# Reordering of the prologue: first-quads weight chain, constant-term matmuls, second batch slice's demodulation, and engine choice for one input difference

A Trainium2 kernel in Tile, reviewed for correctness before it was run.

## The reference

~~~python
import numpy as np
import jax
import jax.numpy as jnp
def _softmax(x, axis=-1):
    return jax.nn.softmax(x, axis=axis)
def _gelu(x):
    return jax.nn.gelu(x, approximate=True)
def _silu(x):
    return jax.nn.silu(x)
def _sigmoid(x):
    return jax.nn.sigmoid(x)
def _layernorm(x, axis=-1, eps=1e-05):
    m = jnp.mean(x, axis=axis, keepdims=True)
    v = jnp.var(x, axis=axis, keepdims=True)
    return (x - m) / jnp.sqrt(v + eps)
def _scatter_add(tgt, idx, src, axis=0):
    return tgt.at[idx].add(src)
def _segment_sum(src, seg, n):
    return jax.ops.segment_sum(src, seg, n)
kernel_name = 'mk_cond_resid_d1_seqx_r4_586c96'
def setup_inputs(seed: int=0):
    np.random.seed(seed)
    _w = jnp.asarray
    def _rec_inputs():
        import jax
        import jax.numpy as jnp
        _rk = jax.random.key(seed)
        x = -0.0003929 + 0.9999 * jax.random.normal(jax.random.fold_in(_rk, 1), (128, 64, 1024), jnp.float32)
        _lenS = 64 - jax.random.randint(jax.random.fold_in(_rk, 7), (128,), 0, max(1, 64 // 4) + 1, jnp.int32)
        _lenS2 = 64 - jax.random.randint(jax.random.fold_in(_rk, 8), (128,), 0, max(1, 64 // 4) + 1, jnp.int32)
        cond_512 = 0.00782532 + 1.00527 * jax.random.normal(jax.random.fold_in(_rk, 11), (128, 128), jnp.float32)
        return (x, cond_512)
    x, cond_512 = _rec_inputs()
    def _L0_cond_setup():
        import jax, jax.numpy as jnp
        from jax import lax
        import numpy as np
        CIN, COUT, K, STYLE_DIM = (64, 64, 3, 128)
        N_LAYERS = 4
        TYPES = ('same', 'upsample', 'same', 'downsample')
        SCALE = 1.0 / float(np.sqrt(CIN * K ** 2))
        EPS = 1e-08
        _BK = np.array([1.0, 3.0, 3.0, 1.0], dtype=np.float32)
        BLUR_K = _BK / _BK.sum()
        def _blur(x, kern, pad):
            B, C, _ = x.shape
            xp = jnp.pad(x, ((0, 0), (0, 0), (pad[0], pad[1])))
            w = jnp.broadcast_to(kern.astype(x.dtype)[None, None, :], (C, 1, kern.shape[0]))
            return lax.conv_general_dilated(xp, w, (1,), 'VALID', feature_group_count=C, dimension_numbers=('NCH', 'OIH', 'NCH'))
        def _conv_same(x, w):
            p = (K - 1) // 2
            return lax.conv_general_dilated(x[None], w, (1,), [(p, p)], dimension_numbers=('NCH', 'OIH', 'NCH'))[0]
        def _conv_down(x, w):
            return lax.conv_general_dilated(x[None], w, (2,), 'VALID', dimension_numbers=('NCH', 'OIH', 'NCH'))[0]
        def _conv_up(x, w_t):
            return lax.conv_transpose(x[None], w_t, (2,), 'VALID', dimension_numbers=('NCH', 'IOH', 'NCH'), transpose_kernel=True)[0]
        def _layer(x, style, w, b, mw, mb, typ):
            s = style @ mw.T + mb
            weight = SCALE * w * s[:, None, :, None]
            demod = lax.rsqrt(jnp.sum(weight * weight, axis=(2, 3)) + EPS)
            weight = weight * demod[:, :, None, None]
            blur_k = jnp.asarray(BLUR_K)
            if typ == 'same':
                out = jax.vmap(_conv_same)(x, weight) + b[None, :, None]
            elif typ == 'upsample':
                out = jax.vmap(_conv_up)(x, weight.transpose(0, 2, 1, 3)) + b[None, :, None]
                out = _blur(out, 2.0 * blur_k, (1, 1))
            elif typ == 'downsample':
                xb = _blur(x, blur_k, (2, 2))
                out = jax.vmap(_conv_down)(xb, weight) + b[None, :, None]
            else:
                raise NotImplementedError(typ)
            return out
        key = jax.random.key(seed)
        ks = jax.random.split(key, 6)
        B, L = (16, 1024)
        return {'x': jax.random.normal(ks[0], (B, CIN, L), dtype=jnp.float32), 'style': jax.random.normal(ks[1], (B, STYLE_DIM), dtype=jnp.float32), 'weights': jax.random.normal(ks[2], (N_LAYERS, COUT, CIN, K), dtype=jnp.float32), 'biases': jax.random.normal(ks[3], (N_LAYERS, COUT), dtype=jnp.float32) * 0.1, 'mod_w': jax.random.normal(ks[4], (N_LAYERS, CIN, STYLE_DIM), dtype=jnp.float32) / np.sqrt(STYLE_DIM), 'mod_b': 1.0 + 0.1 * jax.random.normal(ks[5], (N_LAYERS, CIN), dtype=jnp.float32)}
    _L0_cond_all = _L0_cond_setup()
    _L0_cond_in = {k: v for k, v in _L0_cond_all.items() if k in ('weights', 'biases', 'mod_w', 'mod_b')}
    del _L0_cond_all
    return {'x': x, 'cond_512': cond_512, 'L0_cond_weights': _L0_cond_in['weights'], 'L0_cond_biases': _L0_cond_in['biases'], 'L0_cond_mod_w': _L0_cond_in['mod_w'], 'L0_cond_mod_b': _L0_cond_in['mod_b']}
def reference(x, cond_512, L0_cond_weights, L0_cond_biases, L0_cond_mod_w, L0_cond_mod_b):
    import jax
    import jax.numpy as jnp
    def _L0_cond_ref(x, style, weights, biases, mod_w, mod_b):
        import jax, jax.numpy as jnp
        from jax import lax
        import numpy as np
        CIN, COUT, K, STYLE_DIM = (64, 64, 3, 128)
        N_LAYERS = 4
        TYPES = ('same', 'upsample', 'same', 'downsample')
        SCALE = 1.0 / float(np.sqrt(CIN * K ** 2))
        EPS = 1e-08
        _BK = np.array([1.0, 3.0, 3.0, 1.0], dtype=np.float32)
        BLUR_K = _BK / _BK.sum()
        def _blur(x, kern, pad):
            B, C, _ = x.shape
            xp = jnp.pad(x, ((0, 0), (0, 0), (pad[0], pad[1])))
            w = jnp.broadcast_to(kern.astype(x.dtype)[None, None, :], (C, 1, kern.shape[0]))
            return lax.conv_general_dilated(xp, w, (1,), 'VALID', feature_group_count=C, dimension_numbers=('NCH', 'OIH', 'NCH'))
        def _conv_same(x, w):
            p = (K - 1) // 2
            return lax.conv_general_dilated(x[None], w, (1,), [(p, p)], dimension_numbers=('NCH', 'OIH', 'NCH'))[0]
        def _conv_down(x, w):
            return lax.conv_general_dilated(x[None], w, (2,), 'VALID', dimension_numbers=('NCH', 'OIH', 'NCH'))[0]
        def _conv_up(x, w_t):
            return lax.conv_transpose(x[None], w_t, (2,), 'VALID', dimension_numbers=('NCH', 'IOH', 'NCH'), transpose_kernel=True)[0]
        def _layer(x, style, w, b, mw, mb, typ):
            s = style @ mw.T + mb
            weight = SCALE * w * s[:, None, :, None]
            demod = lax.rsqrt(jnp.sum(weight * weight, axis=(2, 3)) + EPS)
            weight = weight * demod[:, :, None, None]
            blur_k = jnp.asarray(BLUR_K)
            if typ == 'same':
                out = jax.vmap(_conv_same)(x, weight) + b[None, :, None]
            elif typ == 'upsample':
                out = jax.vmap(_conv_up)(x, weight.transpose(0, 2, 1, 3)) + b[None, :, None]
                out = _blur(out, 2.0 * blur_k, (1, 1))
            elif typ == 'downsample':
                xb = _blur(x, blur_k, (2, 2))
                out = jax.vmap(_conv_down)(xb, weight) + b[None, :, None]
            else:
                raise NotImplementedError(typ)
            return out
        out = x
        for i, typ in enumerate(TYPES):
            out = _layer(out, style, weights[i], biases[i], mod_w[i], mod_b[i], typ)
        return out
    x = x + _L0_cond_ref(x, cond_512, L0_cond_weights, L0_cond_biases, L0_cond_mod_w, L0_cond_mod_b)
    return x
_drawn_inputs = setup_inputs
def setup_inputs(seed=0):
    import zlib
    import numpy as np
    out = dict(_drawn_inputs(seed))
    spreads = {}
    factors = {}
    for name, (base, spread) in spreads.items():
        noise = np.random.default_rng([zlib.crc32(name.encode()), seed]).standard_normal(out[name].shape)
        drawn = base * np.exp(spread * noise) if base else spread * noise
        out[name] = jnp.asarray(drawn.astype(out[name].dtype))
    for name, factor in factors.items():
        out[name] = (out[name] * factor).astype(out[name].dtype)
    return out
~~~

## The kernel before

This version passed the check below.

~~~python
from contextlib import ExitStack
import concourse.bass as bass
import concourse.tile as tile
from concourse import mybir
from concourse._compat import with_exitstack
F32 = mybir.dt.float32
AF = mybir.ActivationFunctionType
ALU = mybir.AluOpType
PSUM = bass.MemoryType.PSUM
NL = 4
C = 64
K = 3
EPS = 1e-8
SCALE = 1.0 / float((C * K**2) ** 0.5)
BLUR2 = [x / 32.0 for x in (1.0, 6.0, 15.0, 20.0, 15.0, 6.0, 1.0)]
@with_exitstack
def kernel_body(
    ctx: ExitStack,
    tc: tile.TileContext,
    x: bass.AP,
    x_ends: bass.AP,
    params_s: bass.AP,
    params_io: bass.AP,
    params_oi: bass.AP,
    out: bass.AP,
):
    nc = tc.nc
    B, _, L = x.shape
    P = 128
    NP = B // 2
    NQ = B // 4
    H = L // 2
    HB = B // 2
    NT = 9
    T, Bo = slice(0, C), slice(C, P)
    HALF = (T, Bo)
    nc_v, nc_a, nc_g = nc.vector, nc.scalar, nc.gpsimd
    ctx.enter_context(tc.manual_schedule())
    const = ctx.enter_context(tc.tile_pool(name="const", bufs=1))
    setup = ctx.enter_context(tc.tile_pool(name="setup", bufs=2))
    wd_pool = ctx.enter_context(tc.tile_pool(name="wd_pool", bufs=4))
    s_pool = ctx.enter_context(tc.tile_pool(name="s_pool", bufs=4))
    r_pool = ctx.enter_context(tc.tile_pool(name="r_pool", bufs=4))
    wf_pool = ctx.enter_context(tc.tile_pool(name="wf_pool", bufs=3))
    tpool = ctx.enter_context(tc.tile_pool(name="tpool", bufs=4))
    mpool = ctx.enter_context(tc.tile_pool(name="mpool", bufs=2))
    gpool = ctx.enter_context(tc.tile_pool(name="gpool", bufs=2))
    opool = ctx.enter_context(tc.tile_pool(name="opool", bufs=4))
    ps_conv = ctx.enter_context(tc.tile_pool(name="ps_conv", bufs=2, space=PSUM))
    ps_w = ctx.enter_context(tc.tile_pool(name="ps_w", bufs=1, space=PSUM))
    ps_y = ctx.enter_context(tc.tile_pool(name="ps_y", bufs=1, space=PSUM))
    NM = NL * C
    par_s = const.tile([P, NM + B + 2 * NL], F32, name="par_s")
    par_io = const.tile([P, (NL + 1) * K * C], F32, name="par_io")
    par_oi = const.tile([P, NL * K * C + C], F32, name="par_oi")
    nc.sync.dma_start(par_s, params_s)
    nc.scalar.dma_start(par_io[T], params_io)
    nc.sync.dma_start(par_io[Bo], params_io)
    for rows in HALF:
        nc.sync.dma_start(par_oi[rows], params_oi)
    mwT = par_s[:, :NM].rearrange("s (l c) -> s l c", l=NL)
    styT = par_s[:, NM : NM + B]
    mb = par_s[:, NM + B : NM + B + NL]
    bb = par_s[:, NM + B + NL :]
    wio = par_io[:, : NL * K * C].rearrange("i (l k o) -> i l k o", l=NL, k=K)
    w1r = par_io[:, NL * K * C :].rearrange("i (k o) -> i k o", k=K)
    woi = par_oi[:, : NL * K * C].rearrange("o (l k i) -> o l k i", l=NL, k=K)
    idn = par_oi[:, NL * K * C :]
    NX = 6
    Xs = [const.tile([P, L + 4], F32, name=f"X{i}") for i in range(NX)]
    def load(p):
        if p < NP:
            src = x[2 * p : 2 * p + 2].rearrange("s c l -> (s c) l")
            nc.sync.dma_start(Xs[p % NX][:, 1 : L + 1], src)
    one = const.tile([P, 1], F32, name="one")
    eps = const.tile([P, 1], F32, name="eps")
    Z = const.tile([P, 512], F32, name="Z")
    E = const.tile([P, NT, C], F32, name="E")
    nc_v.memset(one, 1.0)
    nc_v.memset(Z, 0.0)
    nc_v.memset(E, 0.0)
    nc_v.memset(eps, EPS)
    nc_a.activation(one, one, AF.Sqrt)
    for X in Xs:
        nc_g.memset(X[:, 0:1], 0.0)
        nc_g.memset(X[:, L + 1 : L + 4], 0.0)
    for p in range(NX):
        load(p)
    Xe = const.tile([P, B, 8], F32, name="Xe")
    def unit(pool, name):
        if pool is ps_w:
            return [pool.tile([P, 512], F32, tag=f"u{r}", name=f"{name}_{r}") for r in range(2)]
        t = pool.tile([P, 2, 512], F32, tag="u", name=name)
        return [t[:, r, :] for r in range(2)]
    NB = 170
    Y = ps_y.tile([P, 2, 512], F32, name="Y")
    Yv = Y[:, :, : 2 * NB].rearrange("c s (i j) -> c s i j", i=2)
    def zeros_to_y(sets, n):
        for i in range(sets):
            rows = HALF[i % 2]
            for cols in HALF:
                nc.tensor.matmul(
                    Y[cols, i % 2, :n], Z[rows, :C], Z[rows, :n], start=True, stop=True
                )
    sc, ssq, var, dm, nw = (
        const.tile([P, NL, B], F32, name=n) for n in ("sc", "ssq", "var", "dm", "nw")
    )
    wsq = const.tile([P, NL, K, C], F32, name="wsq")
    q2 = const.tile([P, NL, C], F32, name="q2")
    mbs = const.tile([P, NL], F32, name="mbs")
    def by_layer(ps, bs):
        n = bs.stop - bs.start
        return ps[:, : NL * n].rearrange("c (l b) -> c l b", l=NL)
    def mod_matmul(bs, ps):
        for l in range(NL):
            for cols in HALF:
                nc.tensor.matmul(
                    by_layer(ps, bs)[cols, l], mwT[:, l], styT[:, bs], start=True, stop=True
                )
    def mod_scale(bs, src):
        m = mbs[:, :, None].to_broadcast([P, NL, bs.stop - bs.start])
        nc_v.scalar_tensor_tensor(
            sc[:, :, bs], by_layer(src, bs), SCALE, m, op0=ALU.mult, op1=ALU.add
        )
        nc_v.tensor_mul(ssq[:, :, bs], sc[:, :, bs], sc[:, :, bs])
    def var_matmul(bs, ps):
        for l in range(NL):
            for cols in HALF:
                nc.tensor.matmul(
                    by_layer(ps, bs)[cols, l], q2[T, l, :], ssq[T, l, bs], start=True, stop=True
                )
    def var_root(bs, src):
        nc_a.activation(nw[:, :, bs], by_layer(src, bs), AF.Sqrt, bias=eps)
        nc_v.tensor_scalar(var[:, :, bs], by_layer(src, bs), EPS, None, op0=ALU.add)
    def var_inverse(bs, ls=slice(0, NL)):
        nc_v.reciprocal(dm[:, ls, bs], nw[:, ls, bs])
    d2 = const.tile([P, 16], F32, name="d2")
    n2 = const.tile([P, 16], F32, name="n2")
    def newton(v, y, n):
        nc_v.tensor_mul(n, y, v)
        nc_v.scalar_tensor_tensor(n, n, -0.5, y, op0=ALU.mult, op1=ALU.mult)
        nc_v.scalar_tensor_tensor(y, n, 1.5, y, op0=ALU.add, op1=ALU.mult)
    def first_inverse(bs):
        nc_v.reciprocal(d2, nw[:, 2, bs])
        newton(var[:, 2, bs], d2, n2)
    def var_newton(bs):
        newton(var[:, :, bs], dm[:, :, bs], nw[:, :, bs])
    ALT, ODD, DOWN = slice(0, 4, 2), slice(1, 4, 2), (slice(3, 4), slice(1, 2))
    tA, tB, tC, t0, t02, t3 = (
        const.tile([P, NQ, 2], F32, name=n) for n in ("tA", "tB", "tC", "t0", "t02", "t3")
    )
    def table(eng, t, bs, upper, lower, src, mul):
        qs = slice(bs.start // 4, bs.stop // 4)
        for rows, sel in ((T, upper), (Bo, lower)):
            sel = sel if isinstance(sel, tuple) else (sel,)
            n = 2 // len(sel)
            for i, s in enumerate(sel):
                v = src.rearrange("c (q s) -> c q s", s=4)[rows, :, s]
                dst = t[rows, qs, n * i : n * (i + 1)]
                if isinstance(mul, float):
                    eng.tensor_scalar_mul(dst, v, mul)
                else:
                    m = mul.rearrange("c (q s) -> c q s", s=4)[rows, :, s]
                    eng.tensor_mul(dst, v, m)
    def table_A(bs, d):
        table(nc_v, tA, bs, slice(0, 4, 3), slice(1, 3), sc[:, 3, bs], d)
    def tables_s(bs):
        table(nc_g, tB, bs, ALT, DOWN, sc[:, 2, bs], sc[:, 1, bs])
        table(nc_g, t0, bs, ALT, ODD, sc[:, 0, bs], 1.0)
        table(nc_g, t02, bs, ALT, ODD, sc[:, 0, bs], 2.0)
    def tables_d(bs):
        first, last = slice(0, 2), slice(2, 4)
        table(nc_g, tC, bs, first, last, dm[:, 1, bs], dm[:, 0, bs])
        table(nc_g, t3, bs, ALT, ODD, dm[:, 3, bs], var[:, 3, bs])
    def tables(bs):
        table_A(bs, dm[:, 2, bs])
        tables_s(bs)
        tables_d(bs)
    def blur(i, j):
        for b in range(i, j):
            dst = E[:, b : b + K, :]
            nc_v.scalar_tensor_tensor(dst, w1r, BLUR2[b], dst, op0=ALU.mult, op1=ALU.add)
    w3 = wio[:, 3]
    Wq = {}
    chain = {}
    def scaled_copy(eng, dst, src, f):
        if eng is nc_a:
            nc_a.activation(dst, src, AF.Copy, scale=f)
        else:
            eng.tensor_scalar(dst, src, f, None, op0=ALU.mult)
    def scale3(q, engs=(nc_a, nc_a)):
        wd = []
        for j in range(2):
            t = wd_pool.tile([P, K * C], F32, tag="wd", name=f"wd{q}_{j}")
            scaled_copy(
                engs[j], t, w3.rearrange("c k o -> c (k o)"), tA[:, q, j : j + 1]
            )
            wd.append(t)
        chain[q] = wd
    def stage1(q, pool=None, engs=(nc_a, nc_a), between=None):
        wd = chain[q]
        ps = unit(pool or ps_w, f"psS{q}")
        for k in range(K):
            for r, rows in enumerate(HALF):
                for c, cols in enumerate(HALF):
                    src = wd[c if r == 0 else 1 - c]
                    nc.tensor.matmul(
                        ps[r][cols, k * C : (k + K) * C],
                        woi[rows, 2, k, :],
                        src[rows, :],
                        start=(k == 0),
                        stop=(k == K - 1),
                        skip_group_check=True,
                    )
        if between:
            between()
        st = []
        for r in range(2):
            t = s_pool.tile([P, 5, C], F32, tag="S", name=f"S{q}_{r}")
            scaled_copy(
                engs[r], t.rearrange("c a o -> c (a o)"), ps[r][:, : 5 * C], tB[:, q, r : r + 1]
            )
            st.append(t)
        chain[q] = st
        return ps
    def stage2(q, pool=None, engs=(nc_a, nc_a), between=None):
        st = chain[q]
        ps = unit(pool or ps_w, f"psR{q}")
        for n, e in enumerate((-2, -1, 0, 1, 2, 3, 4, 5, 6)):
            if e % 2 == 0:
                a, lo, m = slice(0, 5, 2), e // 2 + 1, 3
            else:
                a, lo, m = slice(1, 4, 2), (e + 3) // 2, 2
            for r, rows in enumerate(HALF):
                for c, cols in enumerate(HALF):
                    src = st[c if r == 0 else 1 - c]
                    nc.tensor.matmul(
                        ps[r][cols, lo * C : (lo + m) * C],
                        E[rows, e + 2, :],
                        src[rows, a, :],
                        start=(n == 0),
                        stop=(n == 8),
                        skip_group_check=True,
                    )
        if between:
            between()
        rt = []
        for r in range(2):
            t = r_pool.tile([P, 7, C], F32, tag="R", name=f"R{q}_{r}")
            scaled_copy(
                engs[r], t.rearrange("c t o -> c (t o)"), ps[r][:, : 7 * C], tC[:, q, r : r + 1]
            )
            rt.append(t)
        chain[q] = rt
        return ps
    def stage3(q, part, pool=None, engs=(nc_a, nc_a)):
        rt = chain[q]
        ps = unit(pool or ps_w, f"psW{q}_{part}")
        if part == 0:
            Wq[q] = (
                wf_pool.tile([P, 2, NT, C], F32, tag="Wf", name=f"Wf{q}"),
                wf_pool.tile([P, 3, 2, K, C], F32, tag="H", name=f"H{q}"),
            )
        W = Wq[q][0]
        t_lo, t_hi = ((0, 5), (5, 9))[part]
        order = (0, 1, 2) if part == 0 else (2, 1, 0)
        for k in order:
            lo, hi = max(t_lo, k), min(t_hi, 7 + k)
            for r, rows in enumerate(HALF):
                for c, cols in enumerate(HALF):
                    nc.tensor.matmul(
                        ps[r][cols, (lo - t_lo) * C : (hi - t_lo) * C],
                        woi[rows, 0, k, :],
                        rt[c][rows, lo - k : hi - k, :],
                        start=(k == order[0]),
                        stop=(k == order[-1]),
                        skip_group_check=True,
                    )
        for r in range(2):
            one, two = t0[:, q, r : r + 1], t02[:, q, r : r + 1]
            p3 = ps[r][:, : 6 * C].rearrange("c (g t o) -> c g t o", g=2, t=K)
            if part == 0:
                w3_ = W[:, r, :6, :].rearrange("c (g t) o -> c g t o", t=K)
                scaled_copy(engs[r], w3_[:, :, :2], p3[:, :, :2], one)
                scaled_copy(engs[r], W[:, r, 2, :], ps[r][:, 2 * C : 3 * C], two)
            else:
                scaled_copy(engs[r], W[:, r, 5:9:3, :], p3[:, :, 0], two)
                scaled_copy(
                    engs[r],
                    W[:, r, 6:8, :].rearrange("c t o -> c (t o)"),
                    ps[r][:, C : 3 * C],
                    one,
                )
        return ps
    def residual(q):
        W = Wq[q][0]
        for r in range(2):
            v = W[:, r, 4, :]
            nc_v.scalar_tensor_tensor(v, idn, t3[:, q, r : r + 1], v, op0=ALU.mult, op1=ALU.add)
    def combine(q):
        W, H_ = Wq[q]
        chain.pop(q)
        a, b, c = (W[:, :, i::K, :] for i in range(K))
        h1, h2, h3 = (H_[:, i] for i in range(3))
        nc_v.scalar_tensor_tensor(h2, c, 0.5, a, op0=ALU.mult, op1=ALU.add)
        nc_v.tensor_add(h1, h2, b)
        nc_v.scalar_tensor_tensor(h3, c, 1.5, h2, op0=ALU.mult, op1=ALU.add)
        nc_v.tensor_sub(h2, h2, b)
        nc_v.scalar_tensor_tensor(h3, b, 2.0, h3, op0=ALU.mult, op1=ALU.add)
    NJ = 2 * NB + 2
    HO = 3 * NB
    Ts = {}
    Gs = {}
    part = {}
    SLOT = {0: 0, 4: 1, 1: 2, 2: 3, 3: 4}
    def at(buf, i):
        return buf[:, i : i + 3 * NJ - 2 : 3]
    def pre1(p):
        if p >= NP:
            return
        X = Xs[p % NX]
        Ts[p] = t = tpool.tile([P, 5, NJ], F32, tag="T", name=f"T{p}")
        Gs[p] = g = gpool.tile([P, 3 * NJ + 1], F32, tag="G", name=f"G{p}")
        n = 3 * NJ + 1
        nc_v.scalar_tensor_tensor(
            g, X[:, 1 : n + 1], 0.5, X[:, :n], op0=ALU.mult, op1=ALU.subtract
        )
        nc_g.tensor_add(t[:, 2], at(g, 2), at(g, 1))
        nc_g.tensor_sub(t[:, 3], at(g, 2), at(g, 1))
    def pre2a(p):
        if p < NP:
            X, t = Xs[p % NX], Ts[p]
            nc_v.tensor_sub(t[:, 4], at(X, 3), at(X, 1))
            load(p + NX)
    def pre2b(p):
        if p >= NP:
            return
        t, g = Ts[p], Gs.pop(p)
        def both(i):
            v = at(g, i)
            return bass.AP(v.tensor, v.offset, [list(v.ap[0]), [1, 2], [3, NJ]])
        nc_v.tensor_sub(t[:, 0:2], both(2), both(0))
    def pre2(p):
        pre2a(p)
        pre2b(p)
    def product(p, m, ps):
        W, H_ = Wq[p // 2]
        r0 = p % 2
        for g in range(3):
            for s, rows in enumerate(HALF):
                for h, cols in enumerate(HALF):
                    if m in (0, 4):
                        w = W[rows, r0, K * g + m // 2, :]
                    else:
                        w = H_[rows, m - 1, r0, g, :]
                    j = NB * h + g
                    nc.tensor.matmul(
                        ps[cols, s, :],
                        w,
                        Ts[p][rows, SLOT[m], j : j + NB],
                        start=(g == 0 and m not in (0, 4)),
                        stop=(g == 2),
                        skip_group_check=True,
                    )
    def m_tile(tag, p, shape=(2, NB)):
        return mpool.tile([P, *shape], F32, tag=tag, name=f"{tag}_{p}")
    def convA12(p):
        if p >= NP:
            return
        ps = ps_conv.tile([P, 2, 512], F32, tag="u", name=f"psA{p}")
        m = [ps[:, :, i * NB : (i + 1) * NB] for i in range(3)]
        product(p, 1, m[0])
        product(p, 2, m[1])
        part[p] = m
    def convA3(p):
        if p >= NP:
            return
        m = part[p]
        product(p, 3, m[2])
        m1 = m_tile("m1", p)
        m3 = m_tile("m3", p, (2, 2, NB))
        nc_a.activation(m1, m[0], AF.Copy, scale=-1.0)
        nc_a.activation(m3[:, :, 0, :], m[2], AF.Copy, scale=1.0 / 6.0)
        nc_a.activation(m3[:, :, 1, :], m[2], AF.Copy, scale=4.0 / 6.0)
        part[p] = (m1, m[1], m3)
    def seed1(p):
        if p >= NP:
            return
        m1, m2, m3 = part.pop(p)
        u, v = m_tile("u", p), m_tile("v", p)
        nc_v.scalar_tensor_tensor(u, m2, -1.0 / 3.0, m1, op0=ALU.mult, op1=ALU.add)
        nc_v.scalar_tensor_tensor(v, m2, 1.0 / 3.0, m1, op0=ALU.mult, op1=ALU.add)
        part[p] = m3, u, v
    y1s = {}
    def seed2(p):
        if p >= NP:
            return
        m3, u, v = part.pop(p)
        y1s[p] = y1 = m_tile("y1", p)
        nc_v.tensor_add(Yv, u[:, :, None, :].to_broadcast([P, 2, 2, NB]), m3)
        nc_v.scalar_tensor_tensor(y1, m3[:, :, 0, :], 2.0, v, op0=ALU.mult, op1=ALU.add)
    def seed(p):
        seed1(p)
        seed2(p)
    os = {}
    def convB(p, between=None):
        product(p, 0, Yv[:, :, 0, :])
        if between:
            between()
        product(p, 4, Yv[:, :, 1, :])
        Ts.pop(p)
        os[p] = opool.tile([P, 2, HO], F32, tag="o", name=f"o{p}")
    def output(p, s):
        b = 2 * p + s
        o = os[p][:, s, :].rearrange("c (j i) -> c i j", i=3)
        for dst, src in ((o[:, 0::2], Yv[:, s]), (o[:, 1], y1s[p][:, s])):
            nc_a.activation(
                dst, src, AF.Identity, bias=oc[:, b : b + 1], scale=dm[:, 3, b : b + 1]
            )
    def store_row(p):
        o = os.pop(p)
        for h, rows in enumerate(HALF):
            n = min(HO, L - 6 - HO * h)
            dst = out[2 * p : 2 * p + 2, :, 3 + HO * h : 3 + HO * h + n]
            nc.sync.dma_start(dst.rearrange("s c l -> c s l"), o[rows, :, :n])
    raw = [const.tile([P, 2, 512], F32, name=f"raw{i}") for i in range(2)]
    turn = [0]
    def slot(matmuls, *ns):
        ps = unit(ps_w, "psE")
        matmuls(ps)
        turn[0] ^= 1
        r = raw[turn[0]]
        for i, n in enumerate(ns):
            nc_a.copy(r[:, i, :n], ps[i][:, :n])
    def last(i, n, j):
        return raw[turn[0]][:, i, : n * j].rearrange("c (b j) -> c b j", j=j)
    a1, b1s, c0f, c2f, Da, oc = (
        const.tile([P, B], F32, name=n) for n in ("a1", "b1s", "c0f", "c2f", "Da", "oc")
    )
    wsum = const.tile([P, 3, C], F32, name="wsum")
    cc = [const.tile([P, B], F32, name=f"cc{l}") for l in range(2)]
    def weight_sums():
        for i, w in enumerate((woi[:, 1], wio[:, 2], wio[:, 3])):
            nc_g.tensor_add(wsum[:, i, :], w[:, 0, :], w[:, 1, :])
            nc_g.tensor_add(wsum[:, i, :], wsum[:, i, :], w[:, 2, :])
    def vectors(bs, eng=nc_v):
        n = bs.stop - bs.start
        eng.tensor_mul(a1[:, bs], sc[:, 2, bs], sc[:, 1, bs])
        eng.tensor_mul(Da[:, bs], sc[:, 3, bs], dm[:, 2, bs])
        eng.tensor_mul(c0f[:, bs], dm[:, 1, bs], bb[:, 0:1].to_broadcast([P, n]))
        eng.tensor_mul(b1s[:, bs], sc[:, 2, bs], bb[:, 1:2].to_broadcast([P, n]))
        eng.tensor_mul(c2f[:, bs], sc[:, 3, bs], bb[:, 2:3].to_broadcast([P, n]))
    def const_matmul(l, bs, ps):
        src = c0f if l == 0 else cc[l - 1]
        for cols in HALF:
            nc.tensor.matmul(
                ps[cols, : bs.stop - bs.start], wsum[T, l, :], src[T, bs], start=True, stop=True
            )
    def const_rest(l, bs, src):
        src = src[:, : bs.stop - bs.start]
        if l == 2:
            nc_v.tensor_mul(oc[:, bs], src, dm[:, 3, bs])
            nc_v.tensor_scalar(oc[:, bs], oc[:, bs], bb[:, 3:4], None, op0=ALU.add)
        else:
            add, f = ((b1s, 2.0), (c2f, 1.0))[l]
            nc_v.tensor_mul(cc[l][:, bs], src, (a1, Da)[l][:, bs])
            nc_v.scalar_tensor_tensor(
                cc[l][:, bs], add[:, bs], f, cc[l][:, bs], op0=ALU.mult, op1=ALU.add
            )
    Xm = const.tile([P, B, 8], F32, name="Xm")
    Xs0 = [Xm[:, :HB], Xm[:, HB:]]
    a0, c0, a2, c2 = (const.tile([P, HB], F32, name=n) for n in ("a0", "c0", "a2", "c2"))
    g1 = const.tile([P, 6, C], F32, name="g1")
    g3 = const.tile([P, 6, C], F32, name="g3")
    Ye = [const.tile([P, HB, 8], F32, name=f"Ye{s}") for s in range(2)]
    Ue = [const.tile([P, HB, 11], F32, name=f"Ue{s}") for s in range(2)]
    Ve = [const.tile([P, HB, 12], F32, name=f"Ve{s}") for s in range(2)]
    Oe = const.tile([P, B, 3], F32, name="Oe")
    def zeros():
        for t in Ye:
            nc_g.memset(t[:, :, 0:1], 0.0)
            nc_g.memset(t[:, :, 7:8], 0.0)
        for t in Ue:
            nc_g.memset(t[:, :, 0:1], 0.0)
            nc_g.memset(t[:, :, 10:11], 0.0)
        for t in Ve:
            nc_g.memset(t[:, :, 0:2], 0.0)
            nc_g.memset(t[:, :, 10:12], 0.0)
        nc_g.memset(g1, 0.0)
        nc_g.memset(g3, 0.0)
    def spread(t, n):
        return t[:, :, None].to_broadcast([P, t.shape[1], n])
    def blurred(g, src, k1, k3):
        for b, f in enumerate((k1, k3, k3, k1)):
            dst = g[:, b : b + K, :]
            nc_v.scalar_tensor_tensor(dst, src, f, dst, op0=ALU.mult, op1=ALU.add)
    def setup0():
        nc_v.tensor_tensor(Xm, Xe, spread(sc[:, 0, :], 8), op=ALU.mult)
        for rows, bs in ((T, slice(0, HB)), (Bo, slice(HB, B))):
            nc_v.tensor_mul(a0[rows], dm[rows, 1, bs], dm[rows, 0, bs])
            nc_v.tensor_copy(c0[rows], c0f[rows, bs])
    def setup1():
        blurred(g1, woi[:, 1], 0.25, 0.75)
    def setup2():
        blurred(g3, wio[:, 3], 0.125, 0.375)
        for rows, bs in ((T, slice(0, HB)), (Bo, slice(HB, B))):
            nc_v.tensor_copy(a2[rows], Da[rows, bs])
            nc_v.tensor_copy(c2[rows], c2f[rows, bs])
    def ends_matmul(ps, n, taps, weight, moving):
        for i in range(taps):
            for r, rows in enumerate(HALF):
                for c, cols in enumerate(HALF):
                    nc.tensor.matmul(
                        ps[r][cols, : HB * n].rearrange("c (b j) -> c b j", j=n),
                        weight(i, r, c)[rows],
                        moving(i, r, c)[rows],
                        start=(i == 0),
                        stop=(i == taps - 1),
                    )
    def ends0(ps):
        ends_matmul(
            ps, 6, K, lambda i, r, c: wio[:, 0, i, :], lambda i, r, c: Xs0[c][:, :, i : i + 6]
        )
    def scaled(dst, s, n, a, c):
        nc_v.tensor_tensor(dst, last(s, HB, n), spread(a, n), op=ALU.mult)
        nc_v.tensor_tensor(dst, dst, spread(c, n), op=ALU.add)
    def rest0(s):
        scaled(Ye[s][:, :, 1:7], s, 6, a0, c0)
    def ends1(part):
        n = 5 - part
        def weight(i, r, c):
            return g1[:, 2 * i + (part if c == 0 else 1 - part), :]
        def moving(i, r, c):
            col = 2 - i + (c + part if c else 0)
            return Ye[c][:, :, col : col + n]
        return lambda ps: ends_matmul(ps, n, K, weight, moving)
    def rest1(part):
        n = 5 - part
        for h in range(2):
            bs = slice(h * HB, (h + 1) * HB)
            dst = Ue[h][:, :, 1 + part : 10 : 2]
            nc_v.tensor_tensor(dst, last(h, HB, n), spread(a1[:, bs], n), op=ALU.mult)
    def rest1_bias(h):
        bs = slice(h * HB, (h + 1) * HB)
        dst = Ue[h][:, :, 1:10]
        nc_v.scalar_tensor_tensor(
            dst, spread(b1s[:, bs], 9), 2.0, dst, op0=ALU.mult, op1=ALU.add
        )
        for rows, col in ((T, 1), (Bo, 9)):
            dst = Ue[h][rows, :, col]
            nc_v.scalar_tensor_tensor(
                dst, b1s[rows, bs], -0.25, dst, op0=ALU.mult, op1=ALU.add
            )
    def ends2(ps):
        ends_matmul(
            ps,
            8,
            K,
            lambda i, r, c: wio[:, 2, i, :],
            lambda i, r, c: Ue[c][:, :, i + r : i + r + 8],
        )
    def rest2(s):
        scaled(Ve[s][:, :, 2:10], s, 8, a2, c2)
    def ends3(ps):
        ends_matmul(
            ps,
            3,
            6,
            lambda i, r, c: g3[:, i, :],
            lambda i, r, c: Ve[c][:, :, i + 2 * c : i + 2 * c + 5 : 2],
        )
    def rest3():
        for h in range(2):
            bs = slice(h * HB, (h + 1) * HB)
            nc_v.tensor_tensor(Oe[:, bs], last(h, HB, 3), spread(dm[:, 3, bs], 3), op=ALU.mult)
    def rest3_bias():
        for rows, xs in ((T, slice(1, 4)), (Bo, slice(4, 7))):
            nc_v.scalar_tensor_tensor(
                Oe[rows], Oe[rows], bb[rows, 3:4], Xe[rows, :, xs], op0=ALU.add, op1=ALU.add
            )
    def store(i, of):
        bs = slice(i * (B // of), (i + 1) * (B // of))
        for rows, ls in ((T, slice(0, 3)), (Bo, slice(L - 3, L))):
            nc.sync.dma_start(out[bs, :, ls].rearrange("b c j -> c b j"), Oe[rows, bs])
    PART = slice(0, 16), slice(16, 32), slice(32, B)
    def constant(l, ps):
        ps = ps[1][:, 512 - 32 :]
        const_matmul(l, PART[0], ps)
        return lambda: const_rest(l, PART[0], ps)
    pm = [unit(ps_conv, f"psM{i}") for i in range(2)]
    BOTH = nc_a, nc_v
    zeros_to_y(2, 512)
    nc_v.tensor_scalar_mul(mbs, mb, SCALE)
    mod_matmul(PART[0], pm[0][0])
    nc_a.activation(wsq[T, :2], wio[T, :2], AF.Square)
    nc_v.tensor_mul(wsq[T, 2:], wio[T, 2:], wio[T, 2:])
    zeros_to_y(4, 256)
    mod_scale(PART[0], pm[0][0])
    nc_v.tensor_add(q2[T], wsq[T, :, 0, :], wsq[T, :, 1, :])
    nc_v.tensor_add(q2[T], q2[T], wsq[T, :, 2, :])
    tables_s(PART[0])
    var_matmul(PART[0], pm[0][1])
    blur(0, 1)
    var_root(PART[0], pm[0][1])
    zeros_to_y(4, 256)
    weight_sums()
    first_inverse(PART[0])
    table_A(PART[0], d2)
    scale3(0, BOTH)
    scale3(1)
    blur(1, 7)
    stage1(0, None, BOTH)
    mod_matmul(PART[1], pm[1][0])
    zeros_to_y(1, 256)
    var_inverse(PART[0])
    var_newton(PART[0])
    tables_d(PART[0])
    vectors(PART[0], nc_g)
    def meanwhile():
        pre1(0)
        pre2a(0)
        mod_scale(PART[1], pm[1][0])
        var_matmul(PART[1], pm[1][1])
    stage2(0, None, BOTH, meanwhile)
    zeros_to_y(2, 512)
    pre1(1)
    stage3(0, 0, None, BOTH)
    scale3(2)
    add0 = constant(0, stage1(1, ps_conv))
    pre2a(1)
    var_root(PART[1], pm[1][1])
    add0()
    stage3(0, 1, None, BOTH)
    add1 = constant(1, stage1(2, ps_conv))
    residual(0)
    combine(0)
    add1()
    ps = stage2(1, ps_conv)
    pre2b(0)
    pre2b(1)
    convA12(0)
    convA3(0)
    stage3(1, 0)
    add2 = constant(2, ps)
    scale3(3)
    pre1(2)
    seed(0)
    add2()
    convA12(1)
    stage3(1, 1)
    convA3(1)
    var_inverse(PART[1])
    var_newton(PART[1])
    tables(PART[1])
    vectors(PART[1], nc_g)
    residual(1)
    combine(1)
    pre2(2)
    pre1(3)
    nc.sync.dma_start(Xe, x_ends)
    zeros()
    REST = PART[2]
    n, n1 = (bs.stop - bs.start for bs in (REST, PART[1]))
    def scales_and_constant(matmul, l):
        def f(ps):
            matmul(REST, ps[0])
            const_matmul(l, PART[1], ps[1])
        return f
    def const1(l):
        const_rest(l, PART[1], raw[turn[0]][:, 1, :])
    SLOTS = {
        0: (scales_and_constant(mod_matmul, 0), NL * n, n1),
        1: (scales_and_constant(var_matmul, 1), NL * n, n1),
        2: (lambda ps: const_matmul(2, PART[1], ps[0]), n1),
        5: (lambda ps: const_matmul(0, REST, ps[0]), n),
        6: (lambda ps: const_matmul(1, REST, ps[0]), n),
        7: (lambda ps: const_matmul(2, REST, ps[0]), n),
        8: (ends0, HB * 6, HB * 6),
        10: (ends1(0), HB * 5, HB * 5),
        11: (ends1(1), HB * 4, HB * 4),
        14: (ends2, HB * 8, HB * 8),
        16: (ends3, HB * 3, HB * 3),
    }
    def after(side):
        return raw[turn[0]][:, side, :]
    EXTRA = {
        (0, 1): lambda: (mod_scale(REST, after(0)), const1(0)),
        (1, 1): lambda: (var_root(REST, after(0)), const1(1)),
        (2, 0): lambda: var_inverse(REST, slice(0, 2)),
        (2, 1): lambda: (const_rest(2, PART[1], after(0)), var_inverse(REST, slice(2, 4))),
        (3, 0): lambda: var_newton(REST),
        (3, 1): lambda: (tables(REST), vectors(REST, nc_g)),
        (4, 1): setup0,
        (5, 1): lambda: const_rest(0, REST, after(0)),
        (6, 0): setup1,
        (6, 1): lambda: const_rest(1, REST, after(0)),
        (7, 0): setup2,
        (7, 1): lambda: const_rest(2, REST, after(0)),
        (8, 1): lambda: rest0(0),
        (9, 0): lambda: rest0(1),
        (10, 1): lambda: rest1(0),
        (11, 1): lambda: rest1(1),
        (12, 1): lambda: rest1_bias(0),
        (13, 0): lambda: rest1_bias(1),
        (14, 1): lambda: rest2(0),
        (15, 0): lambda: rest2(1),
        (16, 1): rest3,
        (17, 0): rest3_bias,
    }
    ENDS = 32
    def stores(q, half):
        for i in range(half, ENDS, 2):
            if 17 + i * 14 // ENDS == q:
                store(i, ENDS)
    for q in range(NQ):
        p = 2 * q
        c, s = q + 2, q + 3
        if c < NQ:
            stage2(c)
        convB(p)
        output(p, 0)
        if c < NQ:
            stage3(c, 0)
        output(p, 1)
        store_row(p)
        convA12(p + 2)
        seed1(p + 1)
        pre2(p + 3)
        seed2(p + 1)
        if c < NQ:
            stage3(c, 1)
        convA3(p + 2)
        if c < NQ:
            residual(c)
            combine(c)
        EXTRA.get((q, 0), lambda: None)()
        stores(q, 0)
        side = SLOTS.get(q)
        convB(p + 1, (lambda: slot(*side)) if side else None)
        output(p + 1, 0)
        output(p + 1, 1)
        store_row(p + 1)
        pre1(p + 4)
        seed(p + 2)
        pre2(p + 4)
        if s < NQ:
            stage1(s)
        if s + 1 < NQ:
            scale3(s + 1)
        EXTRA.get((q, 1), lambda: None)()
        stores(q, 1)
        pre1(p + 5)
        convA12(p + 3)
        convA3(p + 3)
def kernel(x, cond_512, L0_cond_weights, L0_cond_biases, L0_cond_mod_w, L0_cond_mod_b):
    import numpy as np
    import concourse.bacc as bacc
    from concourse.bass_utils import run_bass_kernel_spmd
    x, cond, wts, bs, mw, mb = (
        np.asarray(a)
        for a in (x, cond_512, L0_cond_weights, L0_cond_biases, L0_cond_mod_w, L0_cond_mod_b)
    )
    L = x.shape[2]
    zero = np.zeros_like(x[:, :, :1])
    ends = np.stack(
        [np.concatenate(e, 2) for e in ((zero, x[:, :, :7]), (x[:, :, L - 7 :], zero))]
    )
    twice = lambda a: np.concatenate([a, a], 0)
    flat = lambda a: a.reshape(C, -1)
    mod = mw.transpose(2, 0, 1)
    ins = {
        "x": x,
        "x_ends": ends.transpose(0, 2, 1, 3).reshape(2 * C, -1, 8),
        "params_s": np.concatenate(
            [
                mod.reshape(mod.shape[0], -1),
                cond.T,
                twice(mb.T),
                twice(bs.T),
            ],
            1,
        ),
        "params_io": np.concatenate(
            [
                flat(wts.transpose(2, 0, 3, 1)),
                flat(wts[1].transpose(1, 2, 0)[:, ::-1]),
            ],
            1,
        ),
        "params_oi": np.concatenate(
            [flat(wts.transpose(1, 0, 3, 2)), np.eye(C, dtype=np.float32)], 1
        ),
    }
    nc = bacc.Bacc("TRN2", target_bir_lowering=False, num_devices=1)
    arrays, args = {}, []
    for name, a in ins.items():
        a = np.ascontiguousarray(a)
        arrays[f"in_{name}"] = a
        args.append(
            nc.dram_tensor(f"in_{name}", a.shape, mybir.dt.from_np(a.dtype), kind="ExternalInput").ap()
        )
    args.append(nc.dram_tensor("out_0", x.shape, F32, kind="ExternalOutput").ap())
    with tile.TileContext(nc) as tc:
        kernel_body(tc, *args)
    r = run_bass_kernel_spmd(nc, [arrays], core_ids=[0])
    return r.results[0]["out_0"]
~~~

## The change

The change rearranges the start-up code before the main loop so that TensorE receives the first quads' weight chain earlier and with fewer stalls. The three small constant-term matmuls move to points where TensorE is already busy, two of them directly behind a stage's matmuls through `between(ps)`. The modulation and demodulation of batches 16 to 31 are deferred, with the variance sums placed in a `ps_w` bank. The input difference in `pre2a` goes to GpSimd for the first three pairs to unload VectorE.

~~~diff
--- before.py
+++ after.py
@@ -212,9 +212,9 @@
                         stop=(k == K - 1),
                         skip_group_check=True,
                     )
         if between:
-            between()
+            between(ps)
         st = []
         for r in range(2):
             t = s_pool.tile([P, 5, C], F32, tag="S", name=f"S{q}_{r}")
             scaled_copy(
@@ -242,9 +242,9 @@
                         stop=(n == 8),
                         skip_group_check=True,
                     )
         if between:
-            between()
+            between(ps)
         rt = []
         for r in range(2):
             t = r_pool.tile([P, 7, C], F32, tag="R", name=f"R{q}_{r}")
             scaled_copy(
@@ -326,12 +326,12 @@
             g, X[:, 1 : n + 1], 0.5, X[:, :n], op0=ALU.mult, op1=ALU.subtract
         )
         nc_g.tensor_add(t[:, 2], at(g, 2), at(g, 1))
         nc_g.tensor_sub(t[:, 3], at(g, 2), at(g, 1))
-    def pre2a(p):
+    def pre2a(p, eng=nc_v):
         if p < NP:
             X, t = Xs[p % NX], Ts[p]
-            nc_v.tensor_sub(t[:, 4], at(X, 3), at(X, 1))
+            eng.tensor_sub(t[:, 4], at(X, 3), at(X, 1))
             load(p + NX)
     def pre2b(p):
         if p >= NP:
             return
@@ -582,12 +582,12 @@
         bs = slice(i * (B // of), (i + 1) * (B // of))
         for rows, ls in ((T, slice(0, 3)), (Bo, slice(L - 3, L))):
             nc.sync.dma_start(out[bs, :, ls].rearrange("b c j -> c b j"), Oe[rows, bs])
     PART = slice(0, 16), slice(16, 32), slice(32, B)
-    def constant(l, ps):
-        ps = ps[1][:, 512 - 32 :]
-        const_matmul(l, PART[0], ps)
-        return lambda: const_rest(l, PART[0], ps)
+    def constant(l):
+        return lambda ps: const_matmul(l, PART[0], ps[1][:, 512 - 32 :])
+    def constant_rest(l, ps):
+        const_rest(l, PART[0], ps[1][:, 512 - 32 :])
     pm = [unit(ps_conv, f"psM{i}") for i in range(2)]
     BOTH = nc_a, nc_v
     zeros_to_y(2, 512)
     nc_v.tensor_scalar_mul(mbs, mb, SCALE)
@@ -601,62 +601,64 @@
     tables_s(PART[0])
     var_matmul(PART[0], pm[0][1])
     blur(0, 1)
     var_root(PART[0], pm[0][1])
-    zeros_to_y(4, 256)
+    zeros_to_y(6, 256)
     weight_sums()
     first_inverse(PART[0])
     table_A(PART[0], d2)
     scale3(0, BOTH)
     scale3(1)
-    blur(1, 7)
-    stage1(0, None, BOTH)
-    mod_matmul(PART[1], pm[1][0])
-    zeros_to_y(1, 256)
+    blur(1, 3)
     var_inverse(PART[0])
     var_newton(PART[0])
     tables_d(PART[0])
     vectors(PART[0], nc_g)
-    def meanwhile():
-        pre1(0)
-        pre2a(0)
-        mod_scale(PART[1], pm[1][0])
-        var_matmul(PART[1], pm[1][1])
-    stage2(0, None, BOTH, meanwhile)
+    stage1(0, None, BOTH)
+    zeros_to_y(2, 256)
+    blur(3, 7)
+    pre1(0)
+    stage2(0, None, BOTH)
+    pre2a(0, nc_g)
+    mod_matmul(PART[1], pm[1][0])
     zeros_to_y(2, 512)
     pre1(1)
     stage3(0, 0, None, BOTH)
+    pre2a(1, nc_g)
     scale3(2)
-    add0 = constant(0, stage1(1, ps_conv))
-    pre2a(1)
-    var_root(PART[1], pm[1][1])
-    add0()
+    ps1 = stage1(1, ps_conv, between=constant(0))
+    mod_scale(PART[1], pm[1][0])
+    constant_rest(0, ps1)
     stage3(0, 1, None, BOTH)
-    add1 = constant(1, stage1(2, ps_conv))
+    ps2 = stage1(2, ps_conv, between=constant(1))
     residual(0)
     combine(0)
-    add1()
-    ps = stage2(1, ps_conv)
+    constant_rest(1, ps2)
+    ps1 = stage2(1, ps_conv)
     pre2b(0)
+    convA12(0)
+    constant(2)(ps1)
+    convA3(0)
     pre2b(1)
-    convA12(0)
-    convA3(0)
+    constant_rest(2, ps1)
     stage3(1, 0)
-    add2 = constant(2, ps)
     scale3(3)
     pre1(2)
+    pre2a(2, nc_g)
     seed(0)
-    add2()
     convA12(1)
     stage3(1, 1)
+    residual(1)
+    combine(1)
     convA3(1)
+    ps = unit(ps_w, "psV")[0]
+    var_matmul(PART[1], ps)
+    var_root(PART[1], ps)
     var_inverse(PART[1])
     var_newton(PART[1])
     tables(PART[1])
     vectors(PART[1], nc_g)
-    residual(1)
-    combine(1)
-    pre2(2)
+    pre2b(2)
     pre1(3)
     nc.sync.dma_start(Xe, x_ends)
     zeros()
     REST = PART[2]
~~~

## The check

The check is the build for the chip, then a run in the instruction-level simulator with its race detector on. The run must end, and the outputs must be finite and agree with the reference within bounds. The ways it can end:

A. it passes
B. a data race: two accesses to the same memory (SBUF, PSUM or DRAM) that nothing orders, a PSUM bank conflict among them
C. a semaphore race: a wait that different increments can meet, or an increment or clear that is not ordered with a wait and can change what the wait sees
D. deadlock or hang: instructions wait on each other for ever, whether the build finds the cycle, the simulator stops, or the run times out
E. NaN or inf turns up in an output or on the way
F. wrong values: finite, but they differ from the reference by more than the check allows
G. a read of memory that was never written or still holds another tile's data, or an access out of bounds
H. the build refuses the kernel: no space, an operand or instruction that the hardware rules do not allow, or a check of the builder such as low-precision accumulation
I. the chip stops the program with an error

## The review, before the run

**PSUM slots, `ps_conv` (two slots).** First writes now come in the order psM0, psM1, psS1, psS2, psR1, psA0, psA1.
- psM0 ends at `var_root(PART[0], pm[0][1])`, before psS1.
- psM1 ends at `mod_scale(PART[1], pm[1][0])`, and psS1 at `constant_rest(0, ps1)`. Both precede psS2.
- psS2 ends at `constant_rest(1, ps2)`, before `stage2(1, ps_conv)`.
- psR1 stays open across `convA12(0)`, so two tiles are live. It closes at `constant_rest(2, ps1)`, before `convA12(1)` needs a third.

Every slot wait points backwards in program order, so there is no cycle.

**`ps_w` (one slot per tag).** psS0, psR0, psW0_0, psW0_1, psW1_0, psW1_1 and psV are each drained before the next first write. `unit(ps_w, "psV")[0]` leaves its sibling unwritten. The loop's `psE` with a single output already did that and passed. `by_layer` takes 64 of 512 columns.

**Constant matmul inside a stage.** `constant(0)` and `constant(1)` now write columns 480 to 495 of `ps[1]` before the stage's copies read that bank. Stage 1 uses 320 columns and stage 2 uses 448, so the data is disjoint. `start=True` clears only written-bits over the bank (the Trainium skill, "PSUM — Partial Sum Buffer"). The stage's accumulation has finished by then, so its data stays. `mod_matmul` already restarts within one bank for each layer and then reads all of it.

**Least trusted: same-bank reads by two engines.** Formerly the constant matmul stood between the ScalarE copies and the VectorE read in `const_rest`, and ordered them. Now both reads follow the matmul, so ScalarE on `ps[1][:, :320]` and VectorE on columns 480 to 495 depend on bank-level serialisation. The passing version already has this pattern:
- `var_root` reads one bank from ScalarE and then VectorE.
- `seed1` reads `m[1]` needing only `m1`, while ScalarE may still copy `m[2]` from the same banks.

**Written-bits of Y.** `convB` accumulates without a start for m = 0 and 4 on a VectorE seed, so columns 0 to 339 need their bits set. The 256-column calls clear beyond 256, but the last call is still `zeros_to_y(2, 512)`. It covers both banks and both partition halves, before `seed(0)`.

**Data order of the constants.** `constant(0)` needs `c0f` and `wsum`, from `vectors(PART[0], nc_g)` and `weight_sums()`, both earlier. `constant(1)` needs `cc[0]` from `constant_rest(0, ps1)`, and `constant(2)` needs `cc[1]` from `constant_rest(1, ps2)`. Rebinding `ps1` is harmless because `constant_rest` runs at once and holds no closure.

**Deferred PART[1].** `ssq` is written by `mod_scale` before `var_matmul(PART[1], ps)`. Root, inverse, Newton and tables follow in order. Quads 0 to 3 use only PART[0]. The first PART[1] table read is `scale3(4)` in trip 0, after `tables(PART[1])`.

**Blur.** Ranges (0,1), (1,3) and (3,7) cover the seven taps once each, and all precede `stage2(0)`.

**SBUF pools.**
- `wd`: four slots; `scale3(2)` follows `stage1(0)`, and `scale3(3)` follows `stage1(1)`.
- `S`: at most S1 and S2, four tiles.
- `G`: two slots; `pre2b(0)` precedes `pre1(2)`, and `pre2b(1)` precedes `pre1(3)`.
- `T`: four tiles before the loop, as before.

**`pre2a` on GpSimd.** Operands are SBUF only. The highest index read is 1026 of 1028. `load(p + NX)` still follows the last reader of X in program order; its readers are now on two engines, which the tile's dependency tracking covers. Each pair gets `pre1`, `pre2a` and `pre2b` once.

**Call signatures.** Stages 1 and 2 call `between(ps)`, and every remaining caller passes a one-argument lambda or nothing. `convB` keeps `between()` with its zero-argument lambda.

**Moved `residual(1)` and `combine(1)`.** They follow `stage3(1, 1)`, and `t3` for quad 1 comes from PART[0]. `convA3(1)` uses quad 0's weights.

**Numerics.** The fp32 operations are unchanged.

Chances: A 94, B 2, C 0.5, D 1, E 0.5, F 1, G 0.5, H 0.5, I 0.
Forecast: A.

## The result

The version failed with a data race.

~~~text
PsumBankConflict: PSUM bank conflict (core 0): PE WRITE(psS1_392) and the earlier PE WRITE(psS1_392) both use PSUM bank 1, partitions 0-31, and nothing orders them: the earlier instruction is PE instruction #127 and engine PE is only synchronized with PE instructions through #92. PSUM collision: two Tensor Engine matmuls from different row tiles (stationary operands at SBUF partitions 64 and 0, tiling mode 64x64) write the same PSUM bank quadrant (partitions 0-63 and 0-63) without ordering. The PE array runs different row tiles of one tiling mode concurrently; on trn2 this is NRT error 1004 (PSUM_COLLISION) at 4 or more fp32 columns per matmul and silently wrong sums at 1-2 columns. Order the two with a semaphore wait, or put them on different banks. (neuron-cc's scheduler fences such pairs, in a pass concourse does not run; Tile serializes the accesses to each PSUM bank.)
Prior Instruction I-403 :  PE Matmult out=[dt.float32@psS1_392_set+640:[[1024, 64], [1, 192]]] in=[dt.float32@wd1_1_257_set+12288:[[192, 64], [1, 192]], dt.float32@par_oi_98_set+53760:[[832, 64], [1, 64]]] start_tensor_calc=False stop_tensor_calc=True tile_size=(64, 64) tile_position=(64, 0) 
Current Instruction I-405 :  PE Matmult wait:S[Pool_49]>=32 out=[dt.float32@psS1_392_set+992:[[1024, 64], [1, 16]]] in=[dt.float32@c0f_159_set:[[128, 64], [1, 16]], dt.float32@wsum_163_set:[[192, 64], [1, 64]]] start_tensor_calc=True stop_tensor_calc=True tile_size=(64, 64) tile_position=(0, 0) 
~~~

## The repair

A later version passed the same check. Against the failing version:

~~~diff
--- before.py
+++ after.py
@@ -584,9 +584,9 @@
             nc.sync.dma_start(out[bs, :, ls].rearrange("b c j -> c b j"), Oe[rows, bs])
     PART = slice(0, 16), slice(16, 32), slice(32, B)
     def constant(l):
-        return lambda ps: const_matmul(l, PART[0], ps[1][:, 512 - 32 :])
+        return lambda ps: const_matmul(l, PART[0], ps[0][:, 512 - 32 :])
     def constant_rest(l, ps):
-        const_rest(l, PART[0], ps[1][:, 512 - 32 :])
+        const_rest(l, PART[0], ps[0][:, 512 - 32 :])
     pm = [unit(ps_conv, f"psM{i}") for i in range(2)]
     BOTH = nc_a, nc_v
     zeros_to_y(2, 512)
~~~

## Why

Two things together cause the fault: where the constant-term matmuls now stand, and which bank they write.

**Bank ownership.** `stage1` loops `for r, rows in enumerate(HALF)` and writes `ps[r]` with `woi[rows, 2, k, :]` and `src[rows, :]`. Bank `ps[0]` is therefore filled only by the row tile at partition 0, and `ps[1]` only by the row tile at partition 64. `const_matmul` takes both operands from the upper half, `wsum[T, l, :], src[T, bs]`, so it runs on row tile 0. The failing version sends it to `ps[1][:, 512 - 32 :]`, the bank of the other row tile.

**The message, decoded.**
- I-403 writes `psS1_392_set+640`. A pair of banks is 1024 columns, so 640 = 512 + 128, which is `r = 1`, `k = 2`. Its operand starts are 12288 = 64 × 192, and 53760 = 64 × 832 + 512 with 512 = 2 × 192 + 2 × 64. Both start at partition 64. It is the `k = 2`, `r = 1`, `c = 0` matmul of `stage1(1, ...)`, reading `wd1_1`.
- I-405 writes +992 = 512 + 480, which is column 480 of `ps[1]`. It reads `c0f` and `wsum` from partition 0. It is the first matmul of `constant(0)`.
- The columns are disjoint, but the bank and quadrants are the same.

**The lost order.** In the passing version `constant(0, stage1(1, ps_conv))` ran `const_matmul` after `stage1` had returned, so after the ScalarE copy of `ps[1]`. That copy had to wait for the row-64 matmuls, and the constant matmul wrote the bank the copy read. This round trip ordered the two sets of writes.

The change passes `between=constant(0)`, so the matmul is issued after the stage's last matmul and before the copies. Its only printed wait is `S[Pool_49]>=32`. The tool finds PE synchronised only through #92, while the earlier write is #127.

`between=constant(1)` on `stage1(2, ps_conv, ...)` has the same shape, though the run stopped before reporting it. `constant(2)(ps1)` comes after the copies of `stage2(1, ps_conv)`, so the old round trip still covers it.

**The repair.** Changing `constant` to `ps[0][:, 512 - 32 :]` puts the matmul in the bank that row tile 0 already fills. The stage's row-64 matmuls may still be in flight, but they write the other bank. No cross-row-tile pair between a stage and its constant matmul remains in one bank of their shared tile, so this cures the fault rather than silencing the check, and it keeps the early placement. The matching line in `constant_rest` only makes the reader follow the data. Columns 480 to 495 are free in `ps[0]` too, since the stages use at most 448.

The edits to `pre2a`, `blur`, `zeros_to_y` and the PART[1] demodulation are unchanged by the repair and have no part in the fault. Moving the constant matmuls back behind the copies should also restore the order (not run).

**Not settled.** The message says that Tile serialises accesses to each PSUM bank, yet this pair got no wait. The evidence does not show why.

## On a chip

It can do harm on a chip: the Trainium skill, "PSUM — Partial Sum Buffer", reports that TensorE writes from different row tiles of one tiling mode into one bank and quadrant raise error 1004 at four or more columns per matmul, and these write 192 and 16. Whether this pair really overlaps in time depends on when the wait on `S[Pool_49]` clears, which nothing shown measures.

## The review in hindsight

The step that went wrong is "The stage's accumulation has finished by then, so its data stays." It took issue order on TensorE for non-overlap and asked only about disjoint columns and written-bits. It never compared the row tiles of the two writers.

The code shows the mismatch directly. `stage1` ties `rows` to `ps[r]`, while `const_matmul` hard-codes `T` on its operands and was aimed at `ps[1]`. The skill's PSUM page states that different row tiles may not write one bank at the same time.

The review came close. It observed that "Formerly the constant matmul stood between the ScalarE copies and the VectorE read in `const_rest`, and ordered them." It used that lost order only to ask about the two readers. The same copies had also ordered the constant matmul behind the row-64 matmuls, and asking what else they ordered would have exposed the pair.

The place it named as least trusted, ScalarE and VectorE reading one bank, was not what was reported. The repaired version keeps that pattern, now in `ps[0]`, and passes.

## What to carry to other kernels

When a small matmul is moved directly behind another group in the same PSUM bank, compare the start partitions of the stationary operands as well as the output columns. Writes from different row tiles of one tiling mode into one bank and quadrant need a wait or an explicit drain between them, or different banks, and disjoint columns do not help. When a copy no longer stands between two matmuls, ask which TensorE writes that copy was ordering, and keep each bank with one row half where the kernel already does so.
